# First version of a batched cross-attention kernel: hi/lo float32r projections and scores, software-pipelined masked softmax, and a separate output-projection and layer-norm block

A Trainium2 kernel in raw Bass, reviewed for correctness before it was run.

## The reference

~~~python
import numpy as np
import jax
import jax.numpy as jnp
def _softmax(x, axis=-1):
    return jax.nn.softmax(x, axis=axis)
def _gelu(x):
    return jax.nn.gelu(x, approximate=True)
def _silu(x):
    return jax.nn.silu(x)
def _sigmoid(x):
    return jax.nn.sigmoid(x)
def _layernorm(x, axis=-1, eps=1e-05):
    m = jnp.mean(x, axis=axis, keepdims=True)
    v = jnp.var(x, axis=axis, keepdims=True)
    return (x - m) / jnp.sqrt(v + eps)
def _scatter_add(tgt, idx, src, axis=0):
    return tgt.at[idx].add(src)
def _segment_sum(src, seg, n):
    return jax.ops.segment_sum(src, seg, n)
kernel_name = 'mk_xattn_seq_d1_seqx_r8_f6de38'
def setup_inputs(seed: int=0):
    np.random.seed(seed)
    _w = jnp.asarray
    def _rec_inputs():
        import jax
        import jax.numpy as jnp
        _rk = jax.random.key(seed)
        x = 7.22e-05 + 1 * jax.random.normal(jax.random.fold_in(_rk, 1), (32, 56, 512), jnp.float32)
        _lenS = 56 - jax.random.randint(jax.random.fold_in(_rk, 7), (32,), 0, max(1, 56 // 4) + 1, jnp.int32)
        _lenS2 = 1500 - jax.random.randint(jax.random.fold_in(_rk, 8), (32,), 0, max(1, 1500 // 4) + 1, jnp.int32)
        _ctx_4096P = jax.random.normal(jax.random.fold_in(_rk, 11), (32, 16, 512), jnp.float32)
        _ctx_4096c = jax.random.dirichlet(jax.random.fold_in(_rk, 511), 0.3 * jnp.ones((16,), jnp.float32), (32, 1500))
        _ctx_4096t = jnp.einsum('bsk,bkd->bsd', _ctx_4096c, _ctx_4096P)
        _ctx_4096t = _ctx_4096t * jax.lax.rsqrt(jnp.mean(jnp.square(_ctx_4096t)) + 1e-12) * 0.953939
        ctx_4096 = 4.13588e-05 + 0.999923 * (_ctx_4096t + 0.3 * jax.random.normal(jax.random.fold_in(_rk, 611), (32, 1500, 512), jnp.float32))
        _validS = jnp.arange(56)[None, :] < _lenS[:, None]
        _validS2 = jnp.arange(1500)[None, :] < _lenS2[:, None]
        _causal = jnp.tril(jnp.ones((56, 56), dtype=bool))
        mask_BxS2_ik0 = jnp.where(jnp.broadcast_to(_validS2[:, :], (32, 1500)), 0, 1).astype(jnp.int32)
        return (x, ctx_4096, mask_BxS2_ik0)
    x, ctx_4096, mask_BxS2_ik0 = _rec_inputs()
    def _L0_xattn_setup():
        import jax, jax.numpy as jnp
        import numpy as np
        H = 512
        NH = 32
        HD = H // NH
        key = jax.random.key(seed)
        ks = jax.random.split(key, 12)
        B, L, V = (2, 128, 128)
        s = 1.0 / np.sqrt(H)
        return {'hidden_states': jax.random.normal(ks[0], (B, L, H), jnp.float32), 'vision_features': jax.random.normal(ks[1], (B, V, H), jnp.float32), 'attention_mask': jax.random.randint(ks[2], (B, V), 0, 2, jnp.int32), 'Wq': jax.random.normal(ks[3], (H, H), jnp.float32) * s, 'bq': jnp.zeros((H,), jnp.float32), 'Wk': jax.random.normal(ks[4], (H, H), jnp.float32) * s, 'bk': jnp.zeros((H,), jnp.float32), 'Wv': jax.random.normal(ks[5], (H, H), jnp.float32) * s, 'bv': jnp.zeros((H,), jnp.float32), 'Wo': jax.random.normal(ks[6], (H, H), jnp.float32) * s, 'bo': jnp.zeros((H,), jnp.float32), 'ln_g': jnp.ones((H,), jnp.float32), 'ln_b': jnp.zeros((H,), jnp.float32)}
    _L0_xattn_all = _L0_xattn_setup()
    _L0_xattn_in = {k: v for k, v in _L0_xattn_all.items() if k in ('Wq', 'bq', 'Wk', 'bk', 'Wv', 'bv', 'Wo', 'bo', 'ln_g', 'ln_b')}
    del _L0_xattn_all
    return {'x': x, 'ctx_4096': ctx_4096, 'mask_BxS2_ik0': mask_BxS2_ik0, 'L0_xattn_Wq': _L0_xattn_in['Wq'], 'L0_xattn_bq': _L0_xattn_in['bq'], 'L0_xattn_Wk': _L0_xattn_in['Wk'], 'L0_xattn_bk': _L0_xattn_in['bk'], 'L0_xattn_Wv': _L0_xattn_in['Wv'], 'L0_xattn_bv': _L0_xattn_in['bv'], 'L0_xattn_Wo': _L0_xattn_in['Wo'], 'L0_xattn_bo': _L0_xattn_in['bo'], 'L0_xattn_ln_g': _L0_xattn_in['ln_g'], 'L0_xattn_ln_b': _L0_xattn_in['ln_b']}
def reference(x, ctx_4096, mask_BxS2_ik0, L0_xattn_Wq, L0_xattn_bq, L0_xattn_Wk, L0_xattn_bk, L0_xattn_Wv, L0_xattn_bv, L0_xattn_Wo, L0_xattn_bo, L0_xattn_ln_g, L0_xattn_ln_b):
    import jax
    import jax.numpy as jnp
    def _L0_xattn_ref(hidden_states, vision_features, attention_mask, Wq, bq, Wk, bk, Wv, bv, Wo, bo, ln_g, ln_b):
        import jax, jax.numpy as jnp
        import numpy as np
        H = 512
        NH = 32
        HD = H // NH
        B, L, _ = hidden_states.shape
        Vn = vision_features.shape[1]
        Q = (hidden_states @ Wq.T + bq).reshape(B, L, NH, HD)
        K = (vision_features @ Wk.T + bk).reshape(B, Vn, NH, HD)
        Vv = (vision_features @ Wv.T + bv).reshape(B, Vn, NH, HD)
        scores = jnp.einsum('blhd,bvhd->bhlv', Q, K) / np.sqrt(HD).astype(np.float32)
        mask = (attention_mask != 0)[:, None, None, :]
        scores = jnp.where(mask, scores, -jnp.inf)
        attn = jax.nn.softmax(scores, axis=-1)
        ctx = jnp.einsum('bhlv,bvhd->blhd', attn, Vv).reshape(B, L, H)
        attn_out = ctx @ Wo.T + bo
        x = hidden_states + attn_out
        mu = jnp.mean(x, axis=-1, keepdims=True)
        var = jnp.mean(jnp.square(x - mu), axis=-1, keepdims=True)
        return (x - mu) / jnp.sqrt(var + 1e-05) * ln_g + ln_b
    x = _L0_xattn_ref(x, ctx_4096, mask_BxS2_ik0, L0_xattn_Wq, L0_xattn_bq, L0_xattn_Wk, L0_xattn_bk, L0_xattn_Wv, L0_xattn_bv, L0_xattn_Wo, L0_xattn_bo, L0_xattn_ln_g, L0_xattn_ln_b)
    return x
_drawn_inputs = setup_inputs
def setup_inputs(seed=0):
    import zlib
    import numpy as np
    out = dict(_drawn_inputs(seed))
    spreads = {'L0_xattn_bq': (0.0, 0.397),
     'L0_xattn_bk': (0.0, 0.8),
     'L0_xattn_bv': (0.0, 0.1),
     'L0_xattn_bo': (0.0, 0.1),
     'L0_xattn_ln_g': (1.0, 0.2),
     'L0_xattn_ln_b': (0.0, 0.1)}
    factors = {}
    for name, (base, spread) in spreads.items():
        noise = np.random.default_rng([zlib.crc32(name.encode()), seed]).standard_normal(out[name].shape)
        drawn = base * np.exp(spread * noise) if base else spread * noise
        out[name] = jnp.asarray(drawn.astype(out[name].dtype))
    for name, factor in factors.items():
        out[name] = (out[name] * factor).astype(out[name].dtype)
    return out
~~~

## The kernel

A first version; none has passed the check yet.

The kernel projects all queries once into a DRAM scratch. It then pipelines 32 batches by 4 head groups over the five engines with hand-written semaphores. Context, K/V weights, K and Q are split into float32r high and low parts so that fast matmuls keep nearly fp32 accuracy. Scores are laid out keys-on-partitions: the softmax maximum goes through PE transposes and a ones-by-diagonal matmul, and the denominator comes from a ones column in V. A second block applies Wo, the residual and the layer norm over 14 row tiles.

~~~python
from contextlib import ExitStack
import concourse.bass as bass
from concourse import mybir
F32 = mybir.dt.float32
F32R = mybir.dt.float32r
I32 = mybir.dt.int32
ALU = mybir.AluOpType
ACT = mybir.ActivationFunctionType
AX = mybir.AxisListType
P = 128
B, L, S, D = 32, 56, 1500, 512
NH, HD = 32, 16
KT = D // P
NG = 4
HG = NH // NG
SC = 125
NC_ = S // SC
NP = 6
SP_ = S // NP
NQ = 3
SQ = S // NQ
CQ = NC_ // NQ
NR = 3
HW = HG * L
HALF = HW // 2
VW = HD + 1
NQB = 4
BPB = B // NQB
ROWS = B * L
NT = ROWS // P
EPS = 1e-5
MQ = HW // 4
def build_attention(nc, ctxT, maskT, xT, x_rows, wqT, wkT, wvT, woT, bq, bk, bv_col, bo, ln_g,
                    ln_b, ident_in, head_mask_in, den_sel_in, q_scratch, att_scratch, out):
    with ExitStack() as ctx:
        def sb(name, shape, dt=F32):
            return ctx.enter_context(nc.sbuf_tensor(name + "_sb", shape, dt))
        def psum(name, shape):
            return ctx.enter_context(nc.psum_tensor(name, shape, F32))
        def sem(name):
            return ctx.enter_context(nc.semaphore(name))
        s_buf = sb("s_buf", [P, 2, NC_, HW])
        wk_hi = sb("wk_hi", [P, KT, D], F32R)
        wk_lo = sb("wk_lo", [P, KT, D], F32R)
        wv_hi = sb("wv_hi", [P, KT, D], F32R)
        wv_lo = sb("wv_lo", [P, KT, D], F32R)
        c_hi = sb("c_hi", [P, KT, S], F32R)
        c_lo = sb("c_lo", [P, KT, S], F32R)
        raw = sb("raw", [P, NR, KT, SP_])
        k_a = sb("k_a", [P, S], F32R)
        k_b = sb("k_b", [P, S], F32R)
        v_sb = sb("v_sb", [P, NC_, NH, VW])
        qd_hi = sb("qd_hi", [P, 2, 2, HALF], F32R)
        qd_lo = sb("qd_lo", [P, 2, 2, HALF], F32R)
        q_raw = sb("q_raw", [P, NG, 2, L])
        q_hi = sb("q_hi", [P, NG, 2, L], F32R)
        q_lo = sb("q_lo", [P, NG, 2, L])
        mx = sb("mx", [P, 2, HW])
        mx_one = sb("mx_one", [P, HW])
        col_max = sb("col_max", [MQ, 4])
        diag = sb("diag", [MQ, 4, MQ])
        mask_i = sb("mask_i", [P, NC_], I32)
        mask_f = sb("mask_f", [P, NC_])
        mask_bias = sb("mask_bias", [P, NC_])
        o_raw = sb("o_raw", [P, 2 * L])
        o_rec = sb("o_rec", [P, 2 * L])
        o_mul = sb("o_mul", [P, 2 * L])
        o_out = sb("o_out", [P, NG, 2, L])
        ident = sb("ident", [P, P])
        ones = sb("ones", [P, P])
        head_mask = sb("head_mask", [P, 4])
        den_sel = sb("den_sel", [P, P])
        bq_sb = sb("bq_sb", [P, KT])
        bq_scaled = sb("bq_scaled", [P, KT])
        bk_sb = sb("bk_sb", [P, KT])
        bv_sb = sb("bv_sb", [P, NG, 2])
        stage = s_buf[:, :, :, :].rearrange("p a c n -> p (a c n)")
        wk_raw = stage[:, 0:KT * D]
        wv_raw = stage[:, KT * D:2 * KT * D]
        wq_raw = stage[:, 2 * KT * D:3 * KT * D].rearrange("p (k n) -> p k n", k=KT)
        NX = BPB * L
        x_at = 3 * KT * D
        x_raw = stage[:, x_at:x_at + 2 * KT * NX].rearrange("p (s k n) -> p s k n", s=2, k=KT)
        q_stage = v_sb[:, :, :, :].rearrange("p c h w -> p (c h w)")[:, 0:4 * NX].rearrange(
            "p (s n) -> p s n", s=4)
        ps_proj = [psum(f"ps_proj{i}", [P, 512]) for i in range(2)]
        ps_score = [psum(f"ps_score{i}", [P, 512]) for i in range(4)]
        ps_o = psum("ps_o", [P, 512])
        ps_max = psum("ps_max", [P, 512])
        weights_loaded = sem("weights_loaded")
        wq_loaded = sem("wq_loaded")
        consts_loaded = sem("consts_loaded")
        x_loaded = [sem(f"x_loaded{i}") for i in range(2)]
        weights_split_hi = sem("weights_split_hi")
        weights_split_lo = sem("weights_split_lo")
        memsets_done = sem("memsets_done")
        bq_ready = sem("bq_ready")
        qproj_done = sem("qproj_done")
        q_evicted = sem("q_evicted")
        q_stored = [sem(f"q_stored{i}") for i in range(4)]
        raw_loaded = [sem(f"raw_loaded{i}") for i in range(NR)]
        batch_loaded = sem("batch_loaded")
        c_hi_ready = sem("c_hi_ready")
        c_lo_ready = sem("c_lo_ready")
        q_hi_ready = sem("q_hi_ready")
        q_lo_ready = sem("q_lo_ready")
        qd_ready = sem("qd_ready")
        maskf_ready = sem("maskf_ready")
        mask_ready = sem("mask_ready")
        kproj_done = sem("kproj_done")
        k_hi_ready = sem("k_hi_ready")
        k_lo_ready = sem("k_lo_ready")
        vproj_done = sem("vproj_done")
        v_ready = sem("v_ready")
        scores_done = sem("scores_done")
        s_ready = sem("s_ready")
        max_step = sem("max_step")
        maxT_done = sem("maxT_done")
        colmax_ready = sem("colmax_ready")
        diag_ready = sem("diag_ready")
        spread_done = sem("spread_done")
        shifted = sem("shifted")
        exp_done = sem("exp_done")
        pv_done = sem("pv_done")
        o_raw_ready = sem("o_raw_ready")
        den_done = sem("den_done")
        rec_ready = sem("rec_ready")
        mul_ready = sem("mul_ready")
        o_ready = sem("o_ready")
        att_stored = sem("att_stored")
        NMAX = 6
        SH = 4
        NSH = NC_ // SH
        QDMA = 32
        BATCH_DMA = QDMA + 16
        block = ctx.enter_context(nc.Block())
        @block.sync
        def _(sp):
            sp.dma_start(wq_raw, wqT.rearrange("p (k n) -> p k n", k=KT)).then_inc(wq_loaded, 16)
            sp.dma_start(x_raw[:, 0], xT[0]).then_inc(x_loaded[0], 16)
            for dst, src in ((ident[:, :], ident_in), (head_mask[:, :], head_mask_in),
                             (den_sel[:, :], den_sel_in), (bq_sb[:, :], bq), (bk_sb[:, :], bk),
                             (bv_sb[:, :, :], bv_col.rearrange("p (g s) -> p g s", g=NG))):
                sp.dma_start(dst, src).then_inc(consts_loaded, 16)
            sp.dma_start(x_raw[:, 1], xT[1]).then_inc(x_loaded[1], 16)
            sp.dma_start(wk_raw, wkT).then_inc(weights_loaded, 16)
            sp.dma_start(wv_raw, wvT).then_inc(weights_loaded, 16)
            def load_piece(b, i, first):
                if not (first and i < NR):
                    sp.wait_ge(c_hi_ready, b * NP + (i + 1 - NR))
                    sp.wait_ge(c_lo_ready, b * NP + (i + 1 - NR))
                sp.dma_start(raw[:, i % NR], ctxT[bass.ds(b, 1), i].rearrange(
                    "o p k n -> (o p) k n")).then_inc(raw_loaded[i % NR], 16)
            def load_queries(b, first):
                if not first:
                    sp.wait_ge(q_lo_ready, b)
                    sp.wait_ge(mask_ready, b)
                for half in range(2):
                    sp.dma_start(q_raw[64 * half:64 * half + 64], q_scratch[bass.ds(b, 1)].rearrange(
                        "o p g s l -> (o p) g s l")).then_inc(batch_loaded, 16)
                sp.dma_start(mask_i[0:SC, :], maskT[bass.ds(b, 1)].rearrange(
                    "o p c -> (o p) c")).then_inc(batch_loaded, 16)
            def store_attention(b):
                sp.wait_ge(o_ready, (b + 1) * NG)
                for j in range(4):
                    sp.dma_start(
                        att_scratch[:, j, :, bass.ds(b, 1)].rearrange("s d o l -> d s (o l)"),
                        o_out[32 * j:32 * j + HD].rearrange("p g s l -> p (g s) l"),
                    ).then_inc(att_stored, 16)
            for i in range(NR):
                load_piece(0, i, True)
            for n in range(NQB):
                for g in range(NG):
                    i = n * NG + g
                    sp.wait_ge(q_evicted, i + 1)
                    for s in range(2):
                        sp.dma_start(
                            q_scratch[n * BPB:(n + 1) * BPB, :, g, s].rearrange("b p l -> p b l"),
                            q_stage[64 * s:64 * s + 64, i % 4].rearrange("p (b l) -> p b l", b=BPB),
                        ).then_inc(q_stored[i % 4], 16)
                if n + 2 < NQB:
                    sp.wait_ge(qproj_done, (n + 1) * NG)
                    sp.dma_start(x_raw[:, n % 2], xT[n + 2]).then_inc(x_loaded[n % 2], 16)
            for i in range(4):
                sp.wait_ge(q_stored[i], 32 * NQB)
            load_queries(0, True)
            for i in range(NR, NP):
                load_piece(0, i, True)
            for i in range(NP):
                if i == NR:
                    load_queries(1, False)
                load_piece(1, i, False)
            with sp.Fori(1, B - 1) as b:
                store_attention(b - 1)
                for i in range(NP):
                    if i == NR:
                        load_queries(b + 1, False)
                    load_piece(b + 1, i, False)
            store_attention(B - 2)
            store_attention(B - 1)
            sp.wait_ge(att_stored, 64 * B)
        @block.tensor
        def _(pe):
            pe.wait_ge(wq_loaded, 16)
            for n in range(NQB):
                pe.wait_ge(x_loaded[n % 2], 16 * (n // 2 + 1))
                for g in range(NG):
                    i = n * NG + g
                    if i >= 4:
                        pe.wait_ge(q_evicted, i - 3)
                    for k in range(KT):
                        mm = nc.tensor.matmul(ps_score[i % 4][:, 0:NX], wq_raw[:, k, g * P:(g + 1) * P],
                                              x_raw[:, n % 2, k], start=(k == 0), stop=(k == KT - 1))
                    mm.then_inc(qproj_done, 1)
            pe.wait_ge(consts_loaded, 96)
            pe.wait_ge(memsets_done, 3)
            pe.wait_ge(weights_split_hi, 2)
            pe.wait_ge(weights_split_lo, 2)
            def project_k(t, b, g, q, first):
                if g == 0:
                    pe.wait_ge(c_hi_ready, b * NP + 2 * q + 2)
                    pe.wait_ge(c_lo_ready, b * NP + 2 * q + 2)
                if g == 2 and q < 2:
                    pe.wait_ge(v_ready, b * NC_ + NC_ - 1 + q)
                elif not (first and g == 0 and q < 2):
                    pe.wait_ge(k_lo_ready, t * NQ + q - 1)
                bank = ps_proj[(g + q) % 2][:, 0:SQ]
                keys = slice(q * SQ, (q + 1) * SQ)
                cols = slice(g * P, (g + 1) * P)
                for k in range(KT):
                    nc.tensor.matmul(bank, wk_hi[:, k, cols], c_hi[:, k, keys], start=(k == 0), stop=False)
                    nc.tensor.matmul(bank, wk_hi[:, k, cols], c_lo[:, k, keys], start=False, stop=False)
                    mm = nc.tensor.matmul(bank, wk_lo[:, k, cols], c_hi[:, k, keys], start=False,
                                          stop=(k == KT - 1))
                mm.then_inc(kproj_done, 1)
            def project_v(b, t):
                for c in range(NC_):
                    keys = slice(c * SC, (c + 1) * SC)
                    if c < 2:
                        pe.wait_ge(k_lo_ready, t * NQ + 2 + c)
                    else:
                        pe.wait_ge(v_ready, b * NC_ + c - 1)
                    bank = ps_proj[c % 2][0:SC, :]
                    for k in range(KT):
                        hi, lo = c_hi[:, k, keys], c_lo[:, k, keys]
                        nc.tensor.matmul(bank, hi, wv_hi[:, k], start=(k == 0), stop=False)
                        nc.tensor.matmul(bank, hi, wv_lo[:, k], start=False, stop=False)
                        mm = nc.tensor.matmul(bank, lo, wv_hi[:, k], start=False, stop=(k == KT - 1))
                    mm.then_inc(vproj_done, 1)
            def scores(t, g, first):
                pe.wait_ge(qd_ready, t + 1)
                for c in range(NC_):
                    if c % CQ == 0:
                        pe.wait_ge(k_hi_ready, t * NQ + c // CQ + 1)
                        pe.wait_ge(k_lo_ready, t * NQ + c // CQ + 1)
                    if not (first and g == 0 and c < 4):
                        pe.wait_ge(s_ready, t * NC_ + c - 3)
                    bank = ps_score[c % 4]
                    for s, kk in enumerate((k_a, k_b)):
                        w = kk[:, c * SC:(c + 1) * SC]
                        o = bank[0:SC, s * HALF:(s + 1) * HALF]
                        nc.tensor.matmul(o, w, qd_hi[:, g % 2, s], start=True, stop=False)
                        mm = nc.tensor.matmul(o, w, qd_lo[:, g % 2, s], start=False, stop=True)
                    mm.then_inc(scores_done, 1)
            def max_transposes(t):
                pe.wait_ge(max_step, (t + 1) * NMAX)
                if not (isinstance(t, int) and t == 0):
                    pe.wait_ge(shifted, t * NSH)
                for i in range(4):
                    mm = nc.tensor.transpose(ps_max[0:MQ, i * SC:(i + 1) * SC],
                                             mx_one[0:SC, i * MQ:(i + 1) * MQ], ident[0:SC, 0:SC])
                mm.then_inc(maxT_done, 1)
            def max_spread(t):
                pe.wait_ge(diag_ready, t + 1)
                nc.tensor.matmul(ps_max[0:SC, 0:HW], ones[0:MQ, 0:SC],
                                 diag[:, :, :].rearrange("p a n -> p (a n)"),
                                 start=True, stop=True).then_inc(spread_done, 1)
            def times_v(t, g):
                if not (isinstance(t, int) and t == 0):
                    pe.wait_ge(o_raw_ready, t)
                    pe.wait_ge(rec_ready, t)
                for c in range(NC_):
                    if c % SH == 0:
                        pe.wait_ge(exp_done, t * NSH + c // SH + 1)
                    for s in range(2):
                        for j in range(4):
                            hh = 4 * s + j
                            mm = nc.tensor.matmul(
                                ps_o[32 * j:32 * j + VW, s * L:(s + 1) * L],
                                v_sb[0:SC, c, g * HG + hh], s_buf[0:SC, g % 2, c, hh * L:(hh + 1) * L],
                                start=(c == 0 and s == 0), stop=(c == NC_ - 1 and s == 1),
                                skip_group_check=True)
                mm.then_inc(pv_done, 1)
            def denominators(t):
                pe.wait_ge(o_raw_ready, t + 1)
                nc.tensor.matmul(ps_o[:, 2 * L:4 * L], den_sel[:, :], o_raw[:, :], start=True,
                                 stop=True, skip_group_check=True).then_inc(den_done, 1)
            def step(b, g, first):
                t = b * NG + g
                begun = not (first and g == 0)
                ended = not (first and g < 2)
                project_k(t, b, g, 0, first)
                if begun:
                    max_transposes(t - 1)
                project_k(t, b, g, 1, first)
                if begun:
                    max_spread(t - 1)
                project_k(t, b, g, 2, first)
                if ended:
                    times_v(t - 2, (g - 2) % NG)
                if g == 1:
                    project_v(b, t)
                scores(t, g, first)
                if ended:
                    denominators(t - 2)
            for g in range(NG):
                step(0, g, True)
            with pe.Fori(1, B) as b:
                for g in range(NG):
                    step(b, g, False)
            last = B * NG - 1
            pe.wait_ge(v_ready, B * NC_)
            times_v(last - 1, NG - 2)
            max_transposes(last)
            max_spread(last)
            denominators(last - 1)
            times_v(last, NG - 1)
            denominators(last)
        @block.scalar
        def _(act):
            act.wait_ge(consts_loaded, 96)
            nc.scalar.mul(bq_scaled[:, :], bq_sb[:, :], HD ** -0.5).then_inc(bq_ready, 1)
            act.wait_ge(bq_ready, 1)
            for i in range(NQB * NG):
                act.wait_ge(qproj_done, i + 1)
                if i >= 4:
                    act.wait_ge(q_stored[i % 4], 32 * (i // 4))
                nc.scalar.activation(q_stage[:, i % 4], ps_score[i % 4][:, 0:NX], ACT.Identity,
                                     bias=bq_scaled[:, i % NG:i % NG + 1],
                                     scale=HD ** -0.5).then_inc(q_evicted, 1)
            act.wait_ge(weights_loaded, 32)
            nc.scalar.copy(wk_hi[:, :, :].rearrange("p k n -> p (k n)"), wk_raw).then_inc(weights_split_hi, 1)
            nc.scalar.copy(wv_hi[:, :, :].rearrange("p k n -> p (k n)"), wv_raw).then_inc(weights_split_hi, 1)
            def split_hi(b, i, first):
                act.wait_ge(raw_loaded[i % NR], (b * 2 + i // NR + 1) * 16)
                if not first:
                    act.wait_ge(kproj_done, (b * NG - 1) * NQ + i // 2 + 1)
                nc.scalar.copy(c_hi[:, :, i * SP_:(i + 1) * SP_], raw[:, i % NR]).then_inc(c_hi_ready, 1)
            def evict_k_hi(t, g, q, first):
                act.wait_ge(kproj_done, t * NQ + q + 1)
                if not (first and g == 0) and q == 0:
                    act.wait_ge(scores_done, t * NC_)
                cols = slice(q * SQ, (q + 1) * SQ)
                bank = ps_proj[(g + q) % 2]
                nc.scalar.activation(k_a[0:64, cols], bank[0:64, 0:SQ], ACT.Identity,
                                     bias=bk_sb[0:64, g:g + 1])
                nc.scalar.activation(k_b[64:128, cols], bank[64:128, 0:SQ], ACT.Identity,
                                     bias=bk_sb[64:128, g:g + 1]).then_inc(k_hi_ready, 1)
            def exps(t, g):
                for i in range(NSH):
                    act.wait_ge(shifted, t * NSH + i + 1)
                    part = s_buf[0:SC, g % 2, i * SH:(i + 1) * SH]
                    nc.scalar.activation(part, part, ACT.Exp).then_inc(exp_done, 1)
            def evict_v(b, first):
                if not first:
                    act.wait_ge(pv_done, b * NG)
                for c in range(NC_):
                    act.wait_ge(vproj_done, b * NC_ + c + 1)
                    nc.scalar.copy(v_sb[0:SC, c, :, 0:HD], ps_proj[c % 2][0:SC, :].rearrange(
                        "p (h d) -> p h d", h=NH)).then_inc(v_ready, 1)
            def evict_scores(t, b, g, first):
                if g == 0:
                    act.wait_ge(mask_ready, b + 1)
                if not (first and g < 2):
                    act.wait_ge(pv_done, t - 1)
                for c in range(NC_):
                    act.wait_ge(scores_done, t * NC_ + c + 1)
                    nc.scalar.activation(s_buf[0:SC, g % 2, c], ps_score[c % 4][0:SC, 0:HW],
                                         ACT.Identity, bias=mask_bias[0:SC, c:c + 1]).then_inc(s_ready, 1)
            for i in range(NP):
                split_hi(0, i, True)
            def step(b, g, first, last):
                t = b * NG + g
                for q in range(NQ):
                    evict_k_hi(t, g, q, first)
                if not (first and g == 0):
                    exps(t - 1, (g - 1) % NG)
                if g == 1:
                    evict_v(b, first)
                if g == 3 and not last:
                    for i in range(NP):
                        split_hi(b + 1, i, False)
                evict_scores(t, b, g, first)
            act.wait_ge(weights_split_lo, 2)
            act.wait_ge(memsets_done, 3)
            for g in range(NG):
                step(0, g, True, False)
            with act.Fori(1, B - 1) as b:
                for g in range(NG):
                    step(b, g, False, False)
            for g in range(NG):
                step(B - 1, g, False, True)
            exps(B * NG - 1, NG - 1)
        @block.vector
        def _(dve):
            nc.vector.memset(ps_o[:, :], 0.0).then_inc(memsets_done, 1)
            nc.vector.memset(ones[:, :], 1.0).then_inc(memsets_done, 1)
            for hi, lo, w, n in ((wk_hi, wk_lo, wk_raw, 1), (wv_hi, wv_lo, wv_raw, 2)):
                dve.wait_ge(weights_split_hi, n)
                nc.vector.tensor_tensor(lo[:, :, :].rearrange("p k n -> p (k n)"), w,
                                        hi[:, :, :].rearrange("p k n -> p (k n)").bitcast(F32),
                                        ALU.subtract).then_inc(weights_split_lo, 1)
            for i in range(4):
                dve.wait_ge(q_stored[i], 32 * NQB)
            nc.vector.memset(v_sb[:, :, :, HD:VW], 1.0).then_inc(memsets_done, 1)
            def evict_k_lo(t, g, q):
                dve.wait_ge(k_hi_ready, t * NQ + q + 1)
                cols = slice(q * SQ, (q + 1) * SQ)
                bank = ps_proj[(g + q) % 2]
                nc.vector.scalar_tensor_tensor(
                    out=k_a[64:128, cols], in0=bank[0:64, 0:SQ], scalar=bk_sb[0:64, g:g + 1],
                    in1=k_a[0:64, cols].bitcast(F32), op0=ALU.add, op1=ALU.subtract)
                nc.vector.scalar_tensor_tensor(
                    out=k_b[0:64, cols], in0=bank[64:128, 0:SQ], scalar=bk_sb[64:128, g:g + 1],
                    in1=k_b[64:128, cols].bitcast(F32), op0=ALU.add, op1=ALU.subtract).then_inc(k_lo_ready, 1)
            def chunk_max(t, g, first):
                part = s_buf[0:SC, g % 2]
                acc = mx[0:SC]
                if not (first and g == 0):
                    dve.wait_ge(maxT_done, t)
                for i in range(5):
                    dve.wait_ge(s_ready, t * NC_ + 2 * i + 4)
                    if i:
                        dve.wait_ge(max_step, t * NMAX + i)
                    nc.vector.tensor_tensor(acc, part[:, 2 * i + 2:2 * i + 4], acc if i else part[:, 0:2],
                                            ALU.max).then_inc(max_step, 1)
                dve.wait_ge(max_step, t * NMAX + 5)
                nc.vector.tensor_tensor(mx_one[0:SC], acc[:, 0], acc[:, 1], ALU.max).then_inc(max_step, 1)
            def partition_max(t):
                dve.wait_ge(maxT_done, t + 1)
                nc.vector.tensor_reduce(col_max[:, :], ps_max[0:MQ, 0:4 * SC].rearrange(
                    "p (a n) -> p a n", a=4), AX.X, ALU.max).then_inc(colmax_ready, 1)
                dve.wait_ge(colmax_ready, t + 1)
                nc.vector.tensor_tensor(
                    diag[:, :, :], ident[0:MQ, 0:MQ].unsqueeze(1).to_broadcast([MQ, 4, MQ]),
                    col_max[:, :].unsqueeze(2).to_broadcast([MQ, 4, MQ]), ALU.mult).then_inc(diag_ready, 1)
            def shift(t, g):
                dve.wait_ge(spread_done, t + 1)
                top = ps_max[0:SC, 0:HW].unsqueeze(1).to_broadcast([SC, SH, HW])
                for i in range(NSH):
                    part = s_buf[0:SC, g % 2, i * SH:(i + 1) * SH]
                    nc.vector.tensor_tensor(part, part, top, ALU.subtract).then_inc(shifted, 1)
            def take_output(t):
                dve.wait_ge(pv_done, t + 1)
                if not (isinstance(t, int) and t == 0):
                    dve.wait_ge(mul_ready, t)
                nc.vector.tensor_copy(o_raw[:, :], ps_o[:, 0:2 * L]).then_inc(o_raw_ready, 1)
            def normalise(t, g, b):
                dve.wait_ge(den_done, t + 1)
                nc.vector.reciprocal(o_rec[:, :], ps_o[:, 2 * L:4 * L]).then_inc(rec_ready, 1)
                dve.wait_ge(rec_ready, t + 1)
                nc.vector.tensor_tensor(o_mul[:, :], o_raw[:, :], o_rec[:, :], ALU.mult).then_inc(mul_ready, 1)
                dve.wait_ge(mul_ready, t + 1)
                if g == 0 and not (isinstance(b, int) and b == 0):
                    dve.wait_ge(att_stored, b * 64)
                nc.vector.tensor_tensor(
                    o_out[:, g], o_mul[:, :].rearrange("p (s l) -> p s l", s=2),
                    bv_sb[:, g].unsqueeze(2).to_broadcast([P, 2, L]), ALU.add).then_inc(o_ready, 1)
            def step(b, g, first):
                t = b * NG + g
                begun = not (first and g == 0)
                ended = not (first and g < 2)
                evict_k_lo(t, g, 0)
                if begun:
                    partition_max(t - 1)
                evict_k_lo(t, g, 1)
                evict_k_lo(t, g, 2)
                if begun:
                    shift(t - 1, (g - 1) % NG)
                if ended:
                    take_output(t - 2)
                chunk_max(t, g, first)
                if ended:
                    normalise(t - 2, (g - 2) % NG, b if g >= 2 else b - 1)
            for g in range(NG):
                step(0, g, True)
            with dve.Fori(1, B) as b:
                for g in range(NG):
                    step(b, g, False)
            last = B * NG - 1
            take_output(last - 1)
            partition_max(last)
            shift(last, NG - 1)
            normalise(last - 1, NG - 2, B - 1)
            take_output(last)
            normalise(last, NG - 1, B - 1)
        @block.gpsimd
        def _(pool):
            def split_lo(b, i):
                pool.wait_ge(c_hi_ready, b * NP + i + 1)
                keys = slice(i * SP_, (i + 1) * SP_)
                nc.gpsimd.tensor_tensor(c_lo[:, :, keys], raw[:, i % NR], c_hi[:, :, keys].bitcast(F32),
                                        ALU.subtract).then_inc(c_lo_ready, 1)
            def split_queries(b):
                pool.wait_ge(batch_loaded, (b + 1) * BATCH_DMA)
                if not (isinstance(b, int) and b == 0):
                    pool.wait_ge(qd_ready, b * NG)
                nc.gpsimd.tensor_copy(q_hi[:, :, :, :], q_raw[:, :, :, :]).then_inc(q_hi_ready, 1)
                pool.wait_ge(q_hi_ready, b + 1)
                nc.gpsimd.tensor_tensor(q_lo[:, :, :, :], q_raw[:, :, :, :], q_hi[:, :, :, :].bitcast(F32),
                                        ALU.subtract).then_inc(q_lo_ready, 1)
            def mask_to_bias(b):
                if not (isinstance(b, int) and b == 0):
                    pool.wait_ge(s_ready, b * NG * NC_)
                nc.gpsimd.tensor_scalar(mask_f[0:SC, :], mask_i[0:SC, :], 0, -3.0e38, ALU.is_equal,
                                        ALU.mult).then_inc(maskf_ready, 1)
                pool.wait_ge(maskf_ready, b + 1)
                nc.gpsimd.tensor_scalar(mask_bias[0:SC, :], mask_f[0:SC, :], 10.0, None,
                                        ALU.mult).then_inc(mask_ready, 1)
            def query_blocks(t, b, g, first):
                if not (first and g < 2):
                    pool.wait_ge(scores_done, (t - 1) * NC_)
                pool.wait_ge(q_lo_ready, b + 1)
                for dst, src in ((qd_hi, q_hi), (qd_lo, q_lo)):
                    for s in range(2):
                        q = src[:, g, s] if src is q_lo else src[:, g, s].bitcast(F32)
                        last = nc.gpsimd.tensor_tensor(
                            dst[:, g % 2, s].rearrange("p (h l) -> p h l", h=4),
                            q.unsqueeze(1).to_broadcast([P, 4, L]),
                            head_mask[:, :].unsqueeze(2).to_broadcast([P, 4, L]), ALU.mult)
                last.then_inc(qd_ready, 1)
            pool.wait_ge(consts_loaded, 96)
            for i in range(NP):
                split_lo(0, i)
            split_queries(0)
            mask_to_bias(0)
            query_blocks(0, 0, 0, True)
            def step(b, g, first, last):
                t = b * NG + g
                if g < 3:
                    query_blocks(t + 1, b, g + 1, first)
                elif not last:
                    split_queries(b + 1)
                    query_blocks(t + 1, b + 1, 0, False)
                    for i in range(NP):
                        pool.wait_ge(kproj_done, t * NQ + i // 2 + 1)
                        split_lo(b + 1, i)
                    mask_to_bias(b + 1)
            for g in range(NG):
                step(0, g, True, False)
            with pool.Fori(1, B - 1) as b:
                for g in range(NG):
                    step(b, g, False, False)
            for g in range(NG):
                step(B - 1, g, False, True)
def build_output(nc, x_rows, woT, bo, ln_g, ln_b, att_scratch, out):
    with ExitStack() as ctx:
        def sb(name, shape):
            return ctx.enter_context(nc.sbuf_tensor(name + "_sb", shape, F32))
        def sem(name):
            return ctx.enter_context(nc.semaphore(name))
        wo_sb = sb("wo_sb", [P, KT, D])
        bo_sb = sb("bo_sb", [P, D])
        g_sb = sb("g_sb", [P, D])
        b_sb = sb("b_sb", [P, D])
        eps = sb("eps", [P, 1])
        att = sb("att", [P, 2, KT, P])
        xr = sb("xr", [P, 2, D])
        xb = sb("xb", [P, 2, D])
        y = sb("y", [P, 2, D])
        yn = sb("yn", [P, 2, D])
        yg = sb("yg", [P, 2, D])
        yo = sb("yo", [P, 2, D])
        stats = sb("stats", [P, 2, 6])
        mv = sb("mv", [P, 2, 2])
        std = sb("std", [P, 2, 1])
        rstd = sb("rstd", [P, 2, 1])
        nmean = sb("nmean", [P, 2, 1])
        ps = [ctx.enter_context(nc.psum_tensor(f"ps_out{i}", [P, 512], F32)) for i in range(2)]
        params_loaded = sem("params_loaded")
        att_loaded = [sem(f"att_loaded{i}") for i in range(2)]
        x_in = [sem(f"x_in{i}") for i in range(2)]
        eps_set = sem("eps_set")
        xb_ready = sem("xb_ready")
        out_done = sem("out_done")
        y_ready = sem("y_ready")
        stats_ready = sem("stats_ready")
        mv_ready = sem("mv_ready")
        std_ready = sem("std_ready")
        rstd_ready = sem("rstd_ready")
        nmean_ready = sem("nmean_ready")
        yn_ready = sem("yn_ready")
        yg_ready = sem("yg_ready")
        yo_ready = sem("yo_ready")
        out_stored = [sem(f"out_stored{i}") for i in range(2)]
        block = ctx.enter_context(nc.Block())
        attT = att_scratch.rearrange("(k s) j d b l -> k (s j d) (b l)", k=KT)
        @block.sync
        def _(sp):
            for dst, src in ((wo_sb[:, :, :], woT.rearrange("p (k n) -> p k n", k=KT)),
                             (bo_sb[:, :], bo.partition_broadcast(P)),
                             (g_sb[:, :], ln_g.partition_broadcast(P)),
                             (b_sb[:, :], ln_b.partition_broadcast(P))):
                sp.dma_start(dst, src).then_inc(params_loaded, 16)
            def load(i, s, first):
                if not first:
                    sp.wait_ge(out_done, 2 * i + s - 1)
                    sp.wait_ge(xb_ready, 2 * i + s - 1)
                sp.dma_start(att[:, s], attT[:, :, bass.ds(i * (2 * P) + s * P, P)].rearrange(
                    "k p n -> p k n")).then_inc(att_loaded[s], 16)
                sp.dma_start(xr[:, s], x_rows[bass.ds(i * (2 * P) + s * P, P)]).then_inc(x_in[s], 16)
            load(0, 0, True)
            load(0, 1, True)
            with sp.Fori(1, NT // 2) as i:
                load(i, 0, False)
                load(i, 1, False)
        @block.tensor
        def _(pe):
            pe.wait_ge(params_loaded, 64)
            def tile(i, s, first):
                pe.wait_ge(att_loaded[s], (i + 1) * 16)
                if not first:
                    pe.wait_ge(y_ready, 2 * i + s - 1)
                for k in range(KT):
                    mm = nc.tensor.matmul(ps[s][:, :], att[:, s, k], wo_sb[:, k], start=(k == 0),
                                          stop=(k == KT - 1))
                mm.then_inc(out_done, 1)
            tile(0, 0, True)
            tile(0, 1, True)
            with pe.Fori(1, NT // 2) as i:
                tile(i, 0, False)
                tile(i, 1, False)
        @block.gpsimd
        def _(pool):
            pool.wait_ge(params_loaded, 64)
            def add_bo(i, s, first):
                pool.wait_ge(x_in[s], (i + 1) * 16)
                if not first:
                    pool.wait_ge(y_ready, 2 * i + s - 1)
                nc.gpsimd.tensor_tensor(xb[:, s], xr[:, s], bo_sb[:, :], ALU.add).then_inc(xb_ready, 1)
            def add_ln_b(i, s, first):
                pool.wait_ge(yg_ready, 2 * i + s + 1)
                if not first:
                    pool.wait_ge(out_stored[s], i * 16)
                nc.gpsimd.tensor_tensor(yo[:, s], yg[:, s], b_sb[:, :], ALU.add).then_inc(yo_ready, 1)
            def pair(i, first):
                add_bo(i, 0, first)
                add_bo(i, 1, first)
                add_ln_b(i, 0, first)
                add_ln_b(i, 1, first)
            pair(0, True)
            with pool.Fori(1, NT // 2) as i:
                pair(i, False)
        @block.vector
        def _(dve):
            nc.vector.memset(eps[:, :], EPS).then_inc(eps_set, 1)
            dve.wait_ge(params_loaded, 64)
            def head(i, s, first):
                n = 2 * i + s
                dve.wait_ge(out_done, n + 1)
                dve.wait_ge(xb_ready, n + 1)
                if not first:
                    dve.wait_ge(yn_ready, n - 1)
                nc.vector.tensor_tensor(y[:, s], ps[s][:, :], xb[:, s], ALU.add).then_inc(y_ready, 1)
                dve.wait_ge(y_ready, n + 1)
                nc.vector.bn_stats(stats[:, s], y[:, s]).then_inc(stats_ready, 1)
                dve.wait_ge(stats_ready, n + 1)
                nc.vector.bn_aggr(mv[:, s], stats[:, s]).then_inc(mv_ready, 1)
            def middle(i, s):
                n = 2 * i + s
                dve.wait_ge(std_ready, n + 1)
                nc.vector.reciprocal(rstd[:, s], std[:, s]).then_inc(rstd_ready, 1)
                dve.wait_ge(rstd_ready, n + 1)
                nc.vector.scalar_tensor_tensor(out=nmean[:, s], in0=mv[:, s, 0:1], scalar=-1.0,
                                               in1=rstd[:, s], op0=ALU.mult,
                                               op1=ALU.mult).then_inc(nmean_ready, 1)
            def tail(i, s, first):
                n = 2 * i + s
                dve.wait_ge(yn_ready, n + 1)
                if not first:
                    dve.wait_ge(yo_ready, n - 1)
                nc.vector.tensor_tensor(yg[:, s], yn[:, s], g_sb[:, :], ALU.mult).then_inc(yg_ready, 1)
            def pair(i, first):
                head(i, 0, first)
                head(i, 1, first)
                middle(i, 0)
                middle(i, 1)
                tail(i, 0, first)
                tail(i, 1, first)
            pair(0, True)
            with dve.Fori(1, NT // 2) as i:
                pair(i, False)
        @block.scalar
        def _(act):
            act.wait_ge(eps_set, 1)
            def root(i, s):
                act.wait_ge(mv_ready, 2 * i + s + 1)
                nc.scalar.activation(std[:, s], mv[:, s, 1:2], ACT.Sqrt,
                                     bias=eps[:, :]).then_inc(std_ready, 1)
            def scale(i, s, first):
                n = 2 * i + s
                act.wait_ge(nmean_ready, n + 1)
                if not first:
                    act.wait_ge(yg_ready, n - 1)
                nc.scalar.activation(yn[:, s], y[:, s], ACT.Identity, bias=nmean[:, s],
                                     scale=rstd[:, s]).then_inc(yn_ready, 1)
            def store(i, s):
                act.wait_ge(yo_ready, 2 * i + s + 1)
                act.dma_start(out[bass.ds(i * (2 * P) + s * P, P)], yo[:, s]).then_inc(out_stored[s], 16)
            def pair(i, first):
                root(i, 0)
                root(i, 1)
                scale(i, 0, first)
                scale(i, 1, first)
                store(i, 0)
                store(i, 1)
            pair(0, True)
            with act.Fori(1, NT // 2) as i:
                pair(i, False)
            for s in range(2):
                act.wait_ge(out_stored[s], 16 * (NT // 2))
def kernel(x, ctx_4096, mask_BxS2_ik0, L0_xattn_Wq, L0_xattn_bq, L0_xattn_Wk, L0_xattn_bk,
           L0_xattn_Wv, L0_xattn_bv, L0_xattn_Wo, L0_xattn_bo, L0_xattn_ln_g, L0_xattn_ln_b):
    import numpy as np
    import concourse.bacc as bacc
    from concourse.bass_utils import run_bass_kernel_spmd
    def c(a):
        return np.ascontiguousarray(a)
    def weight(w):
        return c(np.asarray(w).T.reshape(KT, P, D).transpose(1, 0, 2).reshape(P, KT * D))
    def column(v):
        return c(np.asarray(v).reshape(KT, P).T)
    x = np.asarray(x)
    context = np.asarray(ctx_4096)
    rows = np.arange(P)
    head_mask = ((rows[:, None] % 64) // HD == np.arange(4)[None, :]).astype(np.float32)
    den_sel = ((rows[:, None] % 32 == HD) & (rows[:, None] // 32 == rows[None, :] // 32)).astype(np.float32)
    bv = np.asarray(L0_xattn_bv)
    bv_col = np.zeros((4, 32, NG * 2), bv.dtype)
    bv_col[:, 0:HD] = bv.reshape(NG * 2, 4, HD).transpose(1, 2, 0)
    arrays = {
        "ctxT": c(context.reshape(B, NP, SP_, KT, P).transpose(0, 1, 4, 3, 2)),
        "maskT": c(np.asarray(mask_BxS2_ik0).reshape(B, NC_, SC).transpose(0, 2, 1)),
        "xT": c(x.reshape(NQB, BPB * L, KT, P).transpose(0, 3, 2, 1)),
        "x_rows": c(x.reshape(ROWS, D)),
        "wqT": weight(L0_xattn_Wq), "wkT": weight(L0_xattn_Wk), "wvT": weight(L0_xattn_Wv),
        "woT": weight(L0_xattn_Wo),
        "bq": column(L0_xattn_bq), "bk": column(L0_xattn_bk), "bv_col": c(bv_col.reshape(P, NG * 2)),
        "bo": c(L0_xattn_bo), "ln_g": c(L0_xattn_ln_g), "ln_b": c(L0_xattn_ln_b),
        "ident": np.eye(P, dtype=np.float32), "head_mask": head_mask, "den_sel": den_sel,
    }
    nc = bacc.Bacc("TRN2", target_bir_lowering=False, num_devices=1)
    ap = {n: nc.dram_tensor(n, a.shape, mybir.dt.from_np(a.dtype), kind="ExternalInput").ap()
          for n, a in arrays.items()}
    q_scratch = nc.dram_tensor("q_scratch", (B, 64, NG, 2, L), F32, kind="Internal").ap()
    att_scratch = nc.dram_tensor("att_scratch", (NG * 2, 4, HD, B, L), F32, kind="Internal").ap()
    out = nc.dram_tensor("out", (ROWS, D), F32, kind="ExternalOutput").ap()
    build_attention(nc, ap["ctxT"], ap["maskT"], ap["xT"], ap["x_rows"], ap["wqT"], ap["wkT"],
                    ap["wvT"], ap["woT"], ap["bq"], ap["bk"], ap["bv_col"], ap["bo"], ap["ln_g"],
                    ap["ln_b"], ap["ident"], ap["head_mask"], ap["den_sel"], q_scratch,
                    att_scratch, out)
    build_output(nc, ap["x_rows"], ap["woT"], ap["bo"], ap["ln_g"], ap["ln_b"], att_scratch, out)
    r = run_bass_kernel_spmd(nc, [arrays], core_ids=[0])
    return r.results[0]["out"].reshape(B, L, D)
~~~

## The check

The check is the build for the chip, then a run in the instruction-level simulator with its race detector on. The run must end, and the outputs must be finite and agree with the reference within bounds. The ways it can end:

A. it passes
B. a data race: two accesses to the same memory (SBUF, PSUM or DRAM) that nothing orders, a PSUM bank conflict among them
C. a semaphore race: a wait that different increments can meet, or an increment or clear that is not ordered with a wait and can change what the wait sees
D. deadlock or hang: instructions wait on each other for ever, whether the build finds the cycle, the simulator stops, or the run times out
E. NaN or inf turns up in an output or on the way
F. wrong values: finite, but they differ from the reference by more than the check allows
G. a read of memory that was never written or still holds another tile's data, or an access out of bounds
H. the build refuses the kernel: no space, an operand or instruction that the hardware rules do not allow, or a check of the builder such as low-precision accumulation
I. the chip stops the program with an error

## The review, before the run

**Space.** SBUF comes to about 198.5 KB per partition (`s_buf` 43,008 B, `c_hi`/`c_lo` 48,000 B, weights 32,768 B, `v_sb` 26,112 B), under the roughly 208 KiB usable. PSUM is 2+4+1+1 = 8 banks. The staging views end at float 9,728 of 10,752, and `q_stage` takes 1,792 of 6,528.

**Staging aliases.** ACT overwrites `s_buf` only after `weights_split_lo` 2 and all 16 `qproj_done`. The `v_sb` memset waits for every `q_stored` at 128, and ACT waits for `memsets_done` 3. Safe.

**Raw ring.** `load_piece` waits for `b * NP + (i + 1 - NR)` on both split counters, which is exactly the previous user of the slot. `c_hi` is rewritten only after group 3's K projection of that third, and V was projected in group 1. Safe.

**`ps_proj`.** Uses alternate 0,1,0 / 1,0,1 / V 0..1 / 0,1,0 / 1,0,1. Each use waits for the use two earlier (`t * NQ + q - 1`, or `v_ready` at `NC_ - 1 + q` for group 2). Safe.

**`ps_score`.** `s_ready >= t*12 + c - 3` frees the bank used four chunks before. The first four chunks follow the query evictions through `weights_split_hi`. Safe.

**`ps_o`.** Each quadrant's first matmul clears the written-bits, and s=1 then overwrites its own columns. `denominators` starts only after `times_v` ends and `o_raw_ready` is reached. `times_v` waits for `rec_ready`. Rows 17–31 of each quadrant hold zeros from the memset. Safe.

**`ps_max`, `mx_one`, `diag`.** They are chained by `maxT_done`, `diag_ready`, `spread_done` and `shifted`. Same-engine reads after writes have waits (`max_step`, `colmax_ready`, `rec_ready`, `mul_ready`).

**DMA semaphores.** 48 per batch on `batch_loaded`, 64 on `att_stored`, 32 per slot use on `q_stored`. The next DMAs are gated behind the consumer's wait, so no partial count can satisfy a wait.

**Deadlock.** In step (b,3), SP's pieces 3–5 need Pool's low splits of pieces 0–2. Those follow `split_queries`, whose load SP issued earlier. The tail closes at t=126 and 127. No cycle found.

**Layout.** Head g·8+4s+j lands at rows 32j with column half s. `att_scratch` regroups to feature k·128+s·64+j·16+d. `bv_col`, `head_mask` and `den_sel` agree with this.

**Second block.** Slot waits of the form `2 * i + s - 1` match the use two tiles earlier, over seven pairs. Safe.

**Mask numerics: least trusted.** `mask_to_bias` makes -3.0e38 for masked keys and multiplies by 10.0. The product exceeds fp32 range, so `mask_bias` is -inf, on purpose. `evict_scores` adds it, so whole rows of `s_buf` are -inf in every batch.

The reference attends to keys where the mask is nonzero, which are the positions past `_lenS2`. That is n = 0 to 375 keys at the end of 1,500. Partition p holds keys c·125+p. When n < 125, partitions 0 to 124-n never see an allowed key, so `mx_one` is -inf there. About a third of the batches should fall in that range.

Those rows then go through `nc.tensor.transpose(ps_max[0:MQ, ...], mx_one[0:SC, ...], ident[0:SC, 0:SC])`. The Trainium skill, "TensorE: Matmul & The Clock Gate", describes a PE transpose as a matmul of the data with an identity. If that arithmetic is carried out, one -inf times the identity's zeros is NaN. It spoils every key of that query column, then `col_max`, `diag` and the output. If the transpose only moves data, the -inf survives, the maximum is finite for n ≥ 1, and exp(-inf) gives 0.

A finiteness check on intermediates would trip earlier, at `mask_bias` itself. Leaving out the factor 10 would have kept everything finite and still masked exactly whenever n ≥ 1. No line removes the infinity before the PE.

**Smaller doubts.** Build rules for float32r with 125 stationary columns. Merging `(o p)` on `ctxT`, where the size-1 `o` has a stride that does not match.

A 0.29, B 0.04, C 0.02, D 0.03, E 0.48, F 0.04, G 0.02, H 0.07, I 0.01

Forecast: E

## The result

The version produced NaN or inf.

~~~text
NonfiniteError: mask_bias_sb has 125 nonfinite elements, 100%
~~~

## The repair

A later version passed the same check. Against the failing version:

~~~diff
--- before.py
+++ after.py
@@ -29,6 +29,8 @@
 ROWS = B * L
 NT = ROWS // P
 EPS = 1e-5
+MASKED = -3.0e38
+FLOOR = -1.0e38
 MQ = HW // 4
 def build_attention(nc, ctxT, maskT, xT, x_rows, wqT, wkT, wvT, woT, bq, bk, bv_col, bo, ln_g,
                     ln_b, ident_in, head_mask_in, den_sel_in, q_scratch, att_scratch, out):
@@ -60,7 +62,6 @@
         col_max = sb("col_max", [MQ, 4])
         diag = sb("diag", [MQ, 4, MQ])
         mask_i = sb("mask_i", [P, NC_], I32)
-        mask_f = sb("mask_f", [P, NC_])
         mask_bias = sb("mask_bias", [P, NC_])
         o_raw = sb("o_raw", [P, 2 * L])
         o_rec = sb("o_rec", [P, 2 * L])
@@ -105,7 +106,6 @@
         q_hi_ready = sem("q_hi_ready")
         q_lo_ready = sem("q_lo_ready")
         qd_ready = sem("qd_ready")
-        maskf_ready = sem("maskf_ready")
         mask_ready = sem("mask_ready")
         kproj_done = sem("kproj_done")
         k_hi_ready = sem("k_hi_ready")
@@ -346,6 +346,11 @@
                 if not first:
                     act.wait_ge(kproj_done, (b * NG - 1) * NQ + i // 2 + 1)
                 nc.scalar.copy(c_hi[:, :, i * SP_:(i + 1) * SP_], raw[:, i % NR]).then_inc(c_hi_ready, 1)
+            def round_queries(b):
+                act.wait_ge(batch_loaded, (b + 1) * BATCH_DMA)
+                if not (isinstance(b, int) and b == 0):
+                    act.wait_ge(qd_ready, b * NG)
+                nc.scalar.copy(q_hi[:, :, :, :], q_raw[:, :, :, :]).then_inc(q_hi_ready, 1)
             def evict_k_hi(t, g, q, first):
                 act.wait_ge(kproj_done, t * NQ + q + 1)
                 if not (first and g == 0) and q == 0:
@@ -379,6 +384,7 @@
                                          ACT.Identity, bias=mask_bias[0:SC, c:c + 1]).then_inc(s_ready, 1)
             for i in range(NP):
                 split_hi(0, i, True)
+            round_queries(0)
             def step(b, g, first, last):
                 t = b * NG + g
                 for q in range(NQ):
@@ -387,6 +393,8 @@
                     exps(t - 1, (g - 1) % NG)
                 if g == 1:
                     evict_v(b, first)
+                if g == 3 and not last:
+                    round_queries(b + 1)
                 if g == 3 and not last:
                     for i in range(NP):
                         split_hi(b + 1, i, False)
@@ -435,7 +443,14 @@
                     nc.vector.tensor_tensor(acc, part[:, 2 * i + 2:2 * i + 4], acc if i else part[:, 0:2],
                                             ALU.max).then_inc(max_step, 1)
                 dve.wait_ge(max_step, t * NMAX + 5)
-                nc.vector.tensor_tensor(mx_one[0:SC], acc[:, 0], acc[:, 1], ALU.max).then_inc(max_step, 1)
+                nc.vector.scalar_tensor_tensor(out=mx_one[0:SC], in0=acc[:, 0], scalar=FLOOR, in1=acc[:, 1],
+                                               op0=ALU.max, op1=ALU.max).then_inc(max_step, 1)
+            def mask_to_bias(b):
+                dve.wait_ge(batch_loaded, (b + 1) * BATCH_DMA)
+                if not (isinstance(b, int) and b == 0):
+                    dve.wait_ge(s_ready, b * NG * NC_)
+                nc.vector.tensor_scalar(mask_bias[0:SC, :], mask_i[0:SC, :], 0, MASKED, ALU.is_equal,
+                                        ALU.mult).then_inc(mask_ready, 1)
             def partition_max(t):
                 dve.wait_ge(maxT_done, t + 1)
                 nc.vector.tensor_reduce(col_max[:, :], ps_max[0:MQ, 0:4 * SC].rearrange(
@@ -466,7 +481,7 @@
                 nc.vector.tensor_tensor(
                     o_out[:, g], o_mul[:, :].rearrange("p (s l) -> p s l", s=2),
                     bv_sb[:, g].unsqueeze(2).to_broadcast([P, 2, L]), ALU.add).then_inc(o_ready, 1)
-            def step(b, g, first):
+            def step(b, g, first, last):
                 t = b * NG + g
                 begun = not (first and g == 0)
                 ended = not (first and g < 2)
@@ -480,13 +495,18 @@
                 if ended:
                     take_output(t - 2)
                 chunk_max(t, g, first)
+                if g == 3 and not last:
+                    mask_to_bias(b + 1)
                 if ended:
                     normalise(t - 2, (g - 2) % NG, b if g >= 2 else b - 1)
+            mask_to_bias(0)
             for g in range(NG):
-                step(0, g, True)
-            with dve.Fori(1, B) as b:
+                step(0, g, True, False)
+            with dve.Fori(1, B - 1) as b:
                 for g in range(NG):
-                    step(b, g, False)
+                    step(b, g, False, False)
+            for g in range(NG):
+                step(B - 1, g, False, True)
             last = B * NG - 1
             take_output(last - 1)
             partition_max(last)
@@ -502,21 +522,9 @@
                 nc.gpsimd.tensor_tensor(c_lo[:, :, keys], raw[:, i % NR], c_hi[:, :, keys].bitcast(F32),
                                         ALU.subtract).then_inc(c_lo_ready, 1)
             def split_queries(b):
-                pool.wait_ge(batch_loaded, (b + 1) * BATCH_DMA)
-                if not (isinstance(b, int) and b == 0):
-                    pool.wait_ge(qd_ready, b * NG)
-                nc.gpsimd.tensor_copy(q_hi[:, :, :, :], q_raw[:, :, :, :]).then_inc(q_hi_ready, 1)
                 pool.wait_ge(q_hi_ready, b + 1)
                 nc.gpsimd.tensor_tensor(q_lo[:, :, :, :], q_raw[:, :, :, :], q_hi[:, :, :, :].bitcast(F32),
                                         ALU.subtract).then_inc(q_lo_ready, 1)
-            def mask_to_bias(b):
-                if not (isinstance(b, int) and b == 0):
-                    pool.wait_ge(s_ready, b * NG * NC_)
-                nc.gpsimd.tensor_scalar(mask_f[0:SC, :], mask_i[0:SC, :], 0, -3.0e38, ALU.is_equal,
-                                        ALU.mult).then_inc(maskf_ready, 1)
-                pool.wait_ge(maskf_ready, b + 1)
-                nc.gpsimd.tensor_scalar(mask_bias[0:SC, :], mask_f[0:SC, :], 10.0, None,
-                                        ALU.mult).then_inc(mask_ready, 1)
             def query_blocks(t, b, g, first):
                 if not (first and g < 2):
                     pool.wait_ge(scores_done, (t - 1) * NC_)
@@ -533,7 +541,6 @@
             for i in range(NP):
                 split_lo(0, i)
             split_queries(0)
-            mask_to_bias(0)
             query_blocks(0, 0, 0, True)
             def step(b, g, first, last):
                 t = b * NG + g
@@ -545,7 +552,6 @@
                     for i in range(NP):
                         pool.wait_ge(kproj_done, t * NQ + i // 2 + 1)
                         split_lo(b + 1, i)
-                    mask_to_bias(b + 1)
             for g in range(NG):
                 step(0, g, True, False)
             with pool.Fori(1, B - 1) as b:
@@ -664,6 +670,7 @@
                 nc.vector.tensor_tensor(y[:, s], ps[s][:, :], xb[:, s], ALU.add).then_inc(y_ready, 1)
                 dve.wait_ge(y_ready, n + 1)
                 nc.vector.bn_stats(stats[:, s], y[:, s]).then_inc(stats_ready, 1)
+                dve.wait_ge(params_loaded, 64)
                 dve.wait_ge(stats_ready, n + 1)
                 nc.vector.bn_aggr(mv[:, s], stats[:, s]).then_inc(mv_ready, 1)
             def middle(i, s):
~~~

## Which parts matter

Each of these was run through the same check:

- only the part of the repair at lines 536 to 667 (from `mask_to_bias(0)`) of the failing version: deadlocked ("DeadlockException: Deadlock detected! / simulate(): machine quiescent with 38 timeline(s) still parked — deadlock: /   core 0 I-145: parked on SemWait { wait: SyncWait { sync_type: semaphore, id: 125, ant_name: Some("mask_ready"), wait_mode: sem_ge_imm, wait_value: Some(1), wait_reg: None }, receive_overhead_ns: 0 }")
- the repair without its part at lines 469 to 489 (from `def step(b, g, first):`) of the failing version: deadlocked ("DeadlockException: Deadlock detected! / simulate(): machine quiescent with 38 timeline(s) still parked — deadlock: /   core 0 I-145: parked on SemWait { wait: SyncWait { sync_type: semaphore, id: 124, ant_name: Some("mask_ready"), wait_mode: sem_ge_imm, wait_value: Some(1), wait_reg: None }, receive_overhead_ns: 0 }")

## Why

**The fault.** Two lines in Pool's `mask_to_bias` build the mask bias. The first compares the mask with 0 and multiplies by `-3.0e38`, so `mask_f` is -3.0e38 at a masked key and zero elsewhere. The second multiplies `mask_f` by `10.0` into `mask_bias`. The product is -3.0e39. The largest fp32 magnitude is about 3.4e38, so the result is -inf.

**How the message arises.** The write to `mask_bias[0:SC, :]` covers 125 × 12 = 1,500 elements. The report counts 125, which is the size of one bias operand, `bias=mask_bias[0:SC, c:c+1]`, in `evict_scores`.

The mask is 0 at positions below `_lenS2`, and `_lenS2` is at least 1500 - 375 = 1125 = 9 · 125. Chunks c = 0 to 8 are therefore wholly masked in every batch, and such a column is -inf in all 125 rows. That matches "125 nonfinite elements, 100%". In ACT's code order the first such read is c = 0 of `step(0, 0, True, False)`. The message does not name the instruction, so this placement is an inference from the count.

**What removes it.** The repair's `mask_to_bias` writes `mask_bias` in one Vector instruction, as `is_equal` times `MASKED` = -3.0e38. The factor 10 and `mask_f` are gone. This cures the value and does not merely quiet the checker. A masked score stays near -3.0e38, the later subtraction of an ordinary maximum stays finite, and exp gives 0.

**What the runs of parts show.** Both partial runs deadlocked on `mask_ready` with wait value 1. In code order, two places wait for that value: SP in `load_queries(1, False)`, and ACT at the start of `evict_scores` for batch 0. The report does not say which of them is I-145.

- With only lines 536 to 667 changed, Pool's two calls of `mask_to_bias` are gone and no other engine makes the bias.
- Without lines 469 to 489, Vector's `mask_to_bias` is defined but never called, and Pool's is removed.

In each case no instruction increments `mask_ready`, so this is a missing producer and not a cycle. These runs show that moving the mask work from Pool to Vector needs its calls. They do not show that the move itself was needed.

**Parts that do not touch the overflow.**
- `round_queries`, which moves the `q_hi` copy from Pool to ACT.
- The peeled last batch on Vector, which serves the moved call.
- The second `dve.wait_ge(params_loaded, 64)`, which repeats a wait already passed at the head of that engine's program.

`FLOOR` raises `mx_one` to at least -1.0e38. It acts after `mask_bias` has been read, so it is not what removes the -inf from the bias. By the code's arithmetic it would keep a -inf out of the transposes of `mx_one`, and with any allowed key in the batch it loses to a real score in the maximum over partitions.

**Smallest repair the evidence supports (not run).** Replace `10.0` by `1.0`, leaving everything else on Pool. By the code's arithmetic this removes the overflow; whether that version then passes is not shown.

**Not settled.** No run separates `FLOOR` or the `q_hi` move from the rest. The failing run stopped at the bias, so it does not show whether the -inf would have become NaN in the transposes of `mx_one`. It also does not show whether the failing version had a second fault behind this one.

## On a chip

The code's arithmetic makes the bias -inf in fp32, but nothing shown settles whether the chip's output would be wrong. The Trainium skill, "TensorE: Matmul & The Clock Gate", describes a PE transpose as a matmul with an identity; if -inf is really multiplied by the identity's zeros the output becomes NaN in any batch with fewer than 125 allowed keys, and if the data is only moved, exp(-inf) = 0 and the result can be right.

## The review in hindsight

The forecast was right. The deciding step was "The product exceeds fp32 range, so `mask_bias` is -inf", followed by "A finiteness check on intermediates would trip earlier, at `mask_bias` itself". The tool names that buffer. The proposed cure, leaving out the factor 10, is the arithmetic of the repair's `MASKED`.

One real flaw is the weighting. The argument rested mainly on the transpose and left 0.29 on a pass in case it only moves data. Ending E as listed covers an inf "on the way" as well as one in an output, so the -inf in `mask_bias` already met its wording whatever the transpose does. That more direct route could have been worked out in numbers: `_lenS2` is at least 1125 = 9 · 125, so the first bias column read, c = 0, is wholly -inf in every batch. The review's "whole rows of `s_buf`" holds if a row means the 448 scores of one masked key; what is -inf across all 125 partitions in every batch is the first nine chunks.

Its deadlock, bank and semaphore findings for this version were not contradicted, but the run stopped too early to confirm them.

## What to carry to other kernels

When a mask is built from a large constant, multiply out every factor applied to it and compare the product with the fp32 limit of about 3.4e38, leaving room for the score that is added and the maximum that is subtracted. The repaired version passed with the finite constant -3.0e38, beside `FLOOR`; no run separates the two. When the step that makes a buffer is moved to another engine, move its calls together with its semaphore increments: both half-moved versions deadlocked on `mask_ready`.
